# A change to a kernel

A Trainium2 kernel in raw Bass. Each change is traced through the code before it is run; then its result is given, and at the end why.

## The inputs

From the reference program:

~~~python
kernel_name = 'mk_gnn_resnorm_d1_gnn_r8_4a25e2'
_drawn_inputs = setup_inputs
def setup_inputs(seed: int=0):
    np.random.seed(seed)
    _w = jnp.asarray
    def _rec_inputs():
        import jax
        import jax.numpy as jnp
        _gk = jax.random.key(seed)
        x = -0.0005121 + 1.001 * jax.random.normal(jax.random.fold_in(_gk, 1), (12500, 64), jnp.float32)
        src = jax.random.randint(jax.random.fold_in(_gk, 2), (400000,), 0, 12500, jnp.int32)
        dst = jnp.minimum((12500 * jax.random.uniform(jax.random.fold_in(_gk, 3), (400000,)) ** 2.0).astype(jnp.int32), 99999)
        _o = jnp.argsort(dst, stable=True)
        src = src[_o]
        dst = dst[_o]
        edge_attr_64 = -8.16379e-05 + 0.999858 * jax.random.normal(jax.random.fold_in(_gk, 12), (400000, 64), jnp.float32)
        return (x, src, dst, edge_attr_64)
    x, src, dst, edge_attr_64 = _rec_inputs()
    def _L0_gnn_setup():
        import jax, jax.numpy as jnp
        import numpy as np
        N_NODES = 6250
        N_EDGES = 200000
        HID = 64
        key = jax.random.key(seed)
        ks = jax.random.split(key, 8)
        node_feat = jax.random.normal(ks[0], (N_NODES, HID), dtype=jnp.float32)
        edge_feat = jax.random.normal(ks[1], (N_EDGES, HID), dtype=jnp.float32)
        src = jax.random.randint(ks[2], (N_EDGES,), 0, N_NODES, dtype=jnp.int32)
        dst = jax.random.randint(ks[3], (N_EDGES,), 0, N_NODES, dtype=jnp.int32)
        s1 = 1.0 / np.sqrt(HID)
        s2 = 1.0 / np.sqrt(2 * HID)
        W1 = jax.random.uniform(ks[4], (HID, 2 * HID), jnp.float32, -s1, s1)
        b1 = jax.random.uniform(ks[5], (2 * HID,), jnp.float32, -s1, s1)
        W2 = jax.random.uniform(ks[6], (2 * HID, HID), jnp.float32, -s2, s2)
        b2 = jax.random.uniform(ks[7], (HID,), jnp.float32, -s2, s2)
        return {'node_feat': node_feat, 'edge_feat': edge_feat, 'src': src, 'dst': dst, 'W1': W1, 'b1': b1, 'W2': W2, 'b2': b2}
    _L0_gnn_all = _L0_gnn_setup()
    _L0_gnn_in = {k: v for k, v in _L0_gnn_all.items() if k in ('W1', 'b1', 'W2', 'b2')}
    del _L0_gnn_all
    return {'x': x, 'src': src, 'dst': dst, 'edge_attr_64': edge_attr_64, 'L0_gnn_W1': _L0_gnn_in['W1'], 'L0_gnn_b1': _L0_gnn_in['b1'], 'L0_gnn_W2': _L0_gnn_in['W2'], 'L0_gnn_b2': _L0_gnn_in['b2']}
def setup_inputs(seed=0):
    import zlib
    import numpy as np
    out = dict(_drawn_inputs(seed))
    spreads = {}
    factors = {'L0_gnn_b1': 3.143}
    for name, (base, spread) in spreads.items():
        noise = np.random.default_rng([zlib.crc32(name.encode()), seed]).standard_normal(out[name].shape)
        drawn = base * np.exp(spread * noise) if base else spread * noise
        out[name] = jnp.asarray(drawn.astype(out[name].dtype))
    for name, factor in factors.items():
        out[name] = (out[name] * factor).astype(out[name].dtype)
    return out
~~~

## The kernel

This version passes the check below. Parts that the changes do not touch are left out, as marked.

~~~python
import math
import numpy as np
from collections import namedtuple
from contextlib import ExitStack
import concourse.bass as bass
from concourse import mybir
P = 128
LN_EPS = 1e-5
PARTS = 3
TOP = 256
CROWS = 90
SLOT = 12
FINE = 16
RARE = 1e-7
PACE = 7.4
Unit = namedtuple("Unit", "first width nodes block row passes")
Slot = namedtuple("Slot", "group col n width key_cols pieces")
Piece = namedtuple("Piece", "unit at cols opens closes")
def rare_above(mean, cap):
    if mean >= cap:
        return False
    term, total, k = math.exp(-mean + (cap + 1) * math.log(mean) - math.lgamma(cap + 2)), 0.0, cap + 1
    while term > 1e-30:
        total, k = total + term, k + 1
        term *= mean / k
    return total <= RARE
def plan(n_nodes, n_edges, counted, hi):
    before = lambda n: n_edges * math.sqrt(min(n, n_nodes) / n_nodes)
    spread = lambda e: math.sqrt(e * (1 - e / n_edges))
    end = 1
    while before(end) - 5.5 * spread(before(end)) < counted:
        end += 1
    def runs(n, w):
        d, t = before(n + w) - before(n), 1
        while not rare_above(d, P * t - (FINE - 1)):
            t += 1
        return t
    units, windows, n, block, row, made = [], [], 0, 0, 0, 0
    while n < end:
        best = None
        for w, nodes in ((1, 5), (2, 4), (3, 3), (4, 4)):
            ts = [runs(n + k * w, w) for k in range(nodes // w)]
            cost = sum(t * (85 + 86 * w) for t in ts) / nodes
            if best is None or cost < best[0]:
                best = cost, w, nodes, ts
        _, w, nodes, ts = best
        if units and made % P and units[-1].width != w and set(units[-1].passes) == {1} == set(ts):
            w = units[-1].width
            nodes = w * min(-made % P, {1: 5, 2: 2, 3: 1, 4: 1}[w])
            ts = [runs(n + k * w, w) for k in range(nodes // w)]
            assert set(ts) == {1}
        made += sum(ts)
        if row + nodes > P:
            block, row = block + 1, 0
        units.append(Unit(n, w, nodes, block, row, tuple(ts)))
        n, row = n + nodes, row + nodes
    passes = []
    for u, unit in enumerate(units):
        own = [(unit.first + k * unit.width, j) for k, t in enumerate(unit.passes) for j in range(t)]
        for i, (b, j) in enumerate(own):
            passes.append((u, (b - unit.first) * hi, unit.width, i == 0, i + 1 == len(own)))
            windows.append((b, unit.width, j))
    slots, at = [], 0
    while at < len(passes):
        width, n = passes[at][2], 1
        while (at + n < len(passes) and (at + n) % P and passes[at + n][2] == width and n < SLOT
               and (n + 1) * width <= SLOT):
            n += 1
        pieces = []
        for k in range(n):
            u, col, _, first, last = passes[at + k]
            if not pieces or pieces[-1].unit != u:
                pieces.append(Piece(u, k, [], first, False))
            pieces[-1].cols.append(col)
            pieces[-1] = pieces[-1]._replace(closes=last)
        slots.append(Slot(at // P, at % P, n, width, width * hi, pieces))
        at += n
    groups = -(-at // P)
    ranges = []
    for g in range(groups):
        low, high = windows[g * P][0], windows[min(at, g * P + P) - 1][0]
        a = math.floor((before(low) - 5.5 * spread(before(low))) / FINE) - 1
        b = math.ceil((before(high) + 5.5 * spread(before(high))) / FINE) + 1
        ranges.append((max(0, a), min(counted // FINE, b)))
    return units, slots, windows, ranges
def narrow_chunks(n_nodes, n_edges, chunk, wide, most):
    before = lambda n: n_edges * math.sqrt(min(n, n_nodes) / n_nodes)
    count = 0
    while count < most:
        at = chunk * (count + 1)
        node = math.ceil(n_nodes * ((at + 5.5 * math.sqrt(at * (1 - at / n_edges))) / n_edges) ** 2)
        mean = before(node + wide) - before(node + 1)
        tail = mean - chunk
        if tail <= 0 or math.exp(-tail * tail / (2 * mean)) > RARE:
            break
        count += 1
    return count
def in_sixteens(rows):
    return (0, rows // 16 * 16), (rows // 16 * 16, rows)
def within(value, top):
    return value if isinstance(value, int) else value.with_bounds(min_val=0, max_val=top)
def timeline(units, slots, groups, gathered, counted):
    cost = [x.n * (67 + 51 * x.width) + 290 for x in slots]
    S, total = len(slots), sum(cost)
    FIRST, LAST = 45.0, 20.0 + PACE * gathered
    begin, run = [], 0
    for c in cost:
        begin.append(FIRST + (LAST - FIRST) * run / total)
        run += c
    chunk = (LAST - 20.0) / gathered
    gathers_at = [[] for _ in range(S + 1)]
    s = 0
    for g in range(5 * gathered):
        while s < S and begin[s] < 20.0 + chunk * g / 5:
            s += 1
        gathers_at[s].append(divmod(g, 5))
    pairs = [(20.0 + chunk * (k + 2) + 5.0, "gather", k) for k in range(0, gathered - 1, 2)]
    pairs += [(42.0 + (LAST - 42.0) * (i + 1.) / counted, "count", i) for i in range(0, counted - 1, 2)]
    pairs.sort()
    jobs_at = [[] for _ in range(S + 1)]
    s = 0
    for q in range(0, len(pairs), 2):
        while s < S and begin[s] < pairs[min(q + 1, len(pairs) - 1)][0]:
            s += 1
        for k, (_, kind, i) in enumerate(pairs[q:q + 2], q):
            jobs_at[s] += [(2 * k, kind, i), (2 * k + 1, kind, i + 1)]
    kind, i = ("gather", gathered - 1) if gathered % 2 else ("count", counted - 1)
    jobs_at[S].append((2 * len(pairs), kind, i))
    return gathers_at, jobs_at
def build(nc, x, src, dst, edge_attr, w1, b1, w2, b2, out):
    f32, i32, i16, bf16 = mybir.dt.float32, mybir.dt.int32, mybir.dt.int16, mybir.dt.bfloat16
    f16 = mybir.dt.float16
    ALU, ACT, AX = mybir.AluOpType, mybir.ActivationFunctionType, mybir.AxisListType
    N, D = x.shape
    E = src.shape[0]
    HID = w1.shape[1]
    TILES = 5
    CHUNK = P * TILES
    NCH = E // CHUNK
    ROWS = NCH // TILES
    ROW = TILES * CHUNK
    RT = TILES * TILES
    CCH = CROWS * TILES
    GCH = NCH - CCH
    assert NCH % 2 == 1
    COUNTED = CCH * CHUNK
    assert NCH * CHUNK == E and ROWS * TILES == NCH and ROWS <= P
    SHIFT = 6
    WIN = 1 << SHIFT
    NWIN = -(-N // WIN)
    SLIM = WIN // 2
    NARROW_ROWS = narrow_chunks(N, E, CHUNK, SLIM, CCH) // TILES
    width_of = lambda kind, i: SLIM if kind == "count" and (i | 1) < NARROW_ROWS * TILES else WIN
    HI = -(-N // P)
    LOG_P = P.bit_length() - 1
    FH = 8
    FN = FH * P
    FB = N // FN
    FREST = HI - FB * FH
    LAST = N - (HI - 1) * P
    AGG = max(HI * P, N + WIN)
    assert FB % 2 == 0 and FREST == 2 and FREST * P <= 512
    FINES = ROW // FINE
    CFINE = CROWS * FINES
    UNITS, SLOTS, WINDOWS, RANGES = plan(N, E, COUNTED, HI)
    NU, NS, GROUPS = len(UNITS), len(SLOTS), len(RANGES)
    BLOCKS = UNITS[-1].block + 1
    assert UNITS[-1].first + UNITS[-1].nodes <= N and BLOCKS >= 4 and GROUPS <= P
    SPAN = max(b - a for a, b in RANGES)
    REC = 3 * FINE
    RUN = P // FINE
    PAD = max(0, max(RANGES[r // P][1] + RUN * j + RUN for r, (_, _, j) in enumerate(WINDOWS)) - CFINE)
    assert PAD <= 5 * P
    DENSE = [u for u, x in enumerate(UNITS) if max(x.passes) * P > TOP]
    single = lambda g: len({(w, j) for _, w, j in WINDOWS[g * P:g * P + P]}) == 1 and all(
        n - m == w for (m, w, _), (n, _, _) in zip(WINDOWS[g * P:g * P + P], WINDOWS[g * P + 1:g * P + P]))
    LISTED = next(g for g in range(GROUPS) if all(single(k) for k in range(g, GROUPS)))
    LIST = LISTED * P
    EVEN = [(a, b) for a in range(LISTED, GROUPS) for b in range(a + 1, GROUPS + 1)
# ... lines 180 to 182 left out
    BLOCK_UNITS = [[u for u, x in enumerate(UNITS) if x.block == b] for b in range(BLOCKS)]
    BLOCK_ROWS = [sum(UNITS[u].nodes for u in us) for us in BLOCK_UNITS]
    BLOCK_NODE = [UNITS[us[0]].first for us in BLOCK_UNITS]
    UNIT_END = {p.unit: s for s, x in enumerate(SLOTS) for p in x.pieces if p.closes}
    BLOCK_END = [UNIT_END[us[-1]] for us in BLOCK_UNITS]
    PIECES = [(s, k) for s, x in enumerate(SLOTS) for k in range(len(x.pieces))]
    SLOT_PIECES = [sum(len(x.pieces) for x in SLOTS[:s + 1]) for s in range(NS)]
    UNIT_PIECES = {SLOTS[s].pieces[k].unit: n + 1 for n, (s, k) in enumerate(PIECES)}
    EVICTED = []
# ... lines 192 to 196 left out
    EVICTION = {u: (k, i) for k, us in enumerate(EVICTED) for i, u in enumerate(us)}
    GROUP_FIRST = [next(s for s, x in enumerate(SLOTS) if x.group == g) for g in range(GROUPS)]
    GROUP_LAST = [max(s for s, x in enumerate(SLOTS) if x.group == g) for g in range(GROUPS)]
    GATHERS_AT, JOBS_AT = timeline(UNITS, SLOTS, GROUPS, GCH, CCH)
    PLACE = {(kind, i): place for jobs in JOBS_AT for place, kind, i in jobs}
    at_slots = lambda pairs: {s: [g for t, g in pairs if t == s] for s in {t for t, _ in pairs}}
    EARLY_GROUPS = 2
    later = range(EARLY_GROUPS, GROUPS)
    VISITS = [s for s in range(NS) if JOBS_AT[s]]
    TABLE_AT = {g: max([s for s in VISITS if GROUP_FIRST[g] - 11 < s < GROUP_FIRST[g] - 4] + [max(0, GROUP_FIRST[g] - 11)])
                for g in later}
    SEARCH_LOAD = at_slots([(max(0, TABLE_AT[g] - 13), g) for g in later])
    SEARCH = at_slots([(max(0, TABLE_AT[g] - 6), g) for g in later])
    SUBTRACT = at_slots([(max(0, TABLE_AT[g] - 1), g) for g in later])
    TURN_TABLE = at_slots([(TABLE_AT[g], g) for g in later])
    MULTIPLY, ADD_PARTS, TURN_SUMS, ADD_SUMS = {}, {}, {}, {}
# ... lines 213 to 218 left out
        to = min(s0 + n + 3, NS)
        calm = [t for t in range(to, NS) if not any(k in TURN_TABLE for k in range(t, t + 4))]
        to = ([t for t in calm if t in VISITS and t < to + 6] + calm[:1] + [NS])[0]
        TURN_SUMS.setdefault(to, []).append(b)
        ADD_SUMS.setdefault(min(to + 3, NS), []).append(b)
    XC = PARTS * D + 1
    LAG = 4
    assert all(JOBS_AT[s][0][0] % LAG == 0 for s in VISITS)
    OSLOTS = 4
    RING = 3
    TABLES = 3
    GSLOTS, XSLOTS, CSLOTS = 5, 5, 6
# ... lines 231 to 236 left out
    record_dram = nc.dram_tensor("edge_records", (CFINE + PAD, REC), i16, kind="Internal").ap()
    most_dram = nc.dram_tensor("fine_most", (CFINE,), i16, kind="Internal").ap()
    chunk_dram = nc.dram_tensor("chunk_rows", (2, NCH), i32, kind="Internal").ap()
    with ExitStack() as ctx:
        def sb(name, shape, dt=f32):
            return ctx.enter_context(nc.sbuf_tensor(name, shape, dt))
        def sem(name):
            return ctx.enter_context(nc.semaphore(name))
# ... lines 245 to 261 left out
        gmsg = sb("gmsg", [P, GSLOTS * TILES * D])
        xmsg = sb("xmsg", [P, XSLOTS * TILES * D])
        onehot = [sb(f"onehot{s}", [P, 2 * TILES * WIN]) for s in range(OSLOTS)]
        oh_lo = [sb(f"oh_lo{k}", [P, SLOT * P], bf16) for k in range(RING)]
# ... lines 266 to 283 left out
        w1_sb = sb("w1_sb", [P, HID])
        w2_sb = sb("w2_sb", [HID, D])
        b1_sb = sb("b1_sb", [HID, 1])
        b2_all = sb("b2_all", [P, D])
        eps = sb("eps", [P, 1])
        less_top = sb("less_top", [P, 1])
        zero = sb("zero", [P, 1])
        below_half = sb("below_half", [P, 1])
        ones_f = sb("ones_f", [P, 1])
        signs = sb("signs", [P, 3])
        signs_row = sb("signs_row", [1, 4])
        redo_i = sb("redo_i", [1, 1], i32)
        extra_row, least_row = (counts[0][0:1, 2 * k * NCH:2 * (k + 1) * NCH].bitcast(i32) for k in range(2))
        dst_i, src_i, rel = (lists[0:ROWS, k * ROW:(k + 1) * ROW] for k in range(3))
        dst_i, src_i = dst_i.bitcast(i32), src_i.bitcast(i32)
        stage = x_parts[0:ROWS, 0:HI * PARTS * D].bitcast(f32)
        src_f, hi = stage[:, 0:ROW], stage[0:CROWS, ROW:2 * ROW]
        record_out = counts[0][0:CROWS, 0:FINES * REC].bitcast(f32).rearrange("t (b k) -> t b k", k=REC // 2)
        pad_out = onehot[0][:, 0:5 * REC // 2]
        node_list, run_list = (counts[1][0:1, k * LIST:(k + 1) * LIST].bitcast(i16) for k in range(2))
        assert 2 * LIST <= HI * P - 2 * D and LISTED <= ROWS
        list_i = [onehot[1][0:LISTED, k * P // 2:(k + 1) * P // 2].bitcast(i16) for k in range(2)]
        list_f = [onehot[1][0:LISTED, (k + 1) * P:(k + 2) * P] for k in range(2)]
        XH = HI // 2
        x_all = counts[1][:, :].bitcast(f32)
        assert HI * P == 2 * HI * D
        x_half = [x_all[:, h * XH * D:(h + 1) * XH * D] for h in range(2)]
        x_cols = x_parts[:, :].rearrange("p (h c) -> p h c", c=XC)
        x_part = lambda h, k: x_cols[:, h * XH:(h + 1) * XH, k * D:(k + 1) * D]
        arena = x_parts[:, 0:HI * PARTS * D].bitcast(f32)
        hid = [arena[:, FN * k:FN * (k + 1)] for k in range(2)]
        view = lambda k: arena[:, 2 * FN + FH * D * k:2 * FN + FH * D * (k + 1)].rearrange("p (h f) -> p h f", h=FH)
        res, cen, sq, outb, x_res = ([view(2 * m + k) for k in range(2)] for m in range(5))
        assert 2 * FN + 10 * FH * D <= HI * PARTS * D // 2
        tot, var, std, rstd = ([keys[k][:, m * FH:(m + 1) * FH] for k in range(2)] for m in range(4))
        win_start = oh_lo[0][:, 0:2 * NWIN].bitcast(f32)
        counted_ps = ctx.enter_context(nc.psum_tensor("counted_ps", [P, 2048], f32))
        count_ps = [counted_ps[:, 1024 * k:1024 * k + 1024] for k in range(2)]
        unit_ps = [counted_ps[:, 512 * (k % 2 * 2 + i):512 * (k % 2 * 2 + i) + 512] for k, i in EVICTION.values()]
        chunk_ps = [ctx.enter_context(nc.psum_tensor(f"chunk_ps{k}", [P, 512], f32)) for k in range(2)]
        iota_ps = chunk_ps[1]
        key_pairs, lo_pairs, node_ps = iota_ps[:, 0:2 * HI], iota_ps[:, 2 * HI:2 * HI + P // 2], iota_ps[:, 384:384 + WIN]
        key_ps, lo_ps = key_pairs.bitcast(f16), lo_pairs.bitcast(f16)
        pair_ps = [chunk_ps[0][:, WIN * k:WIN * (k + 1)] for k in range(2)]
        sums_ps = ctx.enter_context(nc.psum_tensor("sums_ps", [P, 512], f32))
        turn_ps = ctx.enter_context(nc.psum_tensor("turn_ps", [P, 512], f32))
        consts_made, lists_made, idents_made = sem("consts_made"), sem("lists_made"), sem("idents_made")
        evens_made = sem("evens_made")
        dst_in, src_in, weights_in, x_in = sem("dst_in"), sem("src_in"), sem("weights_in"), sem("x_in")
        lists_moved, list_read, list_turned, list_kept = (sem("lists_moved"), sem("list_read"), sem("list_turned"),
                                                          sem("list_kept"))
        step, most_made, rel_made, records_made, chunk_made = (sem("step"), sem("most_made"), sem("rel_made"),
                                                               sem("records_made"), sem("chunk_made"))
        src_copied, src_scaled, wide_seen = sem("src_copied"), sem("src_scaled"), sem("wide_seen")
        turned = {n: sem(f"turned_{n}") for n in ("idx", "rel")}
        taken = {n: sem(f"taken_{n}") for n in ("idx", "rel")}
        most_out, records_out, chunk_out_done, chunk_rows_in = (sem("most_out"), sem("records_out"), sem("chunk_out_done"),
                                                                sem("chunk_rows_in"))
        x_pad, x_ones = sem("x_pad"), sem("x_ones")
        parted = [[sem(f"parted{h}_{k}") for k in range(PARTS)] for h in range(2)]
        rest = [sem("rest0"), sem("rest1")]
        biased = sem("biased")
        agg_zeroed, degrees_zeroed, over_zeroed = sem("agg_zeroed"), sem("degrees_zeroed"), sem("over_zeroed")
        most_in = [sem("most_in0"), sem("most_in1")]
        searched, run_ready = sem("searched"), sem("run_ready")
        records_in = [sem("records_in0"), sem("records_in1")]
        keys_ready, tables_turned, tables_copied = sem("keys_ready"), sem("tables_turned"), sem("tables_copied")
        slot_made, piece_used, iotas_set = sem("slot_made"), sem("piece_used"), sem("iotas_set")
        unit_kept, unit_checked = sem("unit_kept"), sem("unit_checked")
        block_summed, sums_copied, sums_turned = sem("block_summed"), sem("sums_copied"), sem("sums_turned")
        degrees_kept, parts_added = sem("degrees_kept"), sem("parts_added")
        cin = [sem(f"cin{s}") for s in range(CSLOTS)]
        gin = [sem(f"gin{s}") for s in range(GSLOTS)]
        gathered = [sem(f"gathered{s}") for s in range(XSLOTS)]
        marked, summed, added = sem("marked"), sem("summed"), sem("added")
        signs_made, signs_summed, redo_step, redo_known = (sem("signs_made"), sem("signs_summed"), sem("redo_step"),
                                                           sem("redo_known"))
        redo_in, redo_gathered, redo_marked = sem("redo_in"), sem("redo_gathered"), sem("redo_marked")
        redo_summed, redo_added = sem("redo_summed"), sem("redo_added")
        redo_done, redo_iota = sem("redo_done"), sem("redo_iota")
        x_res_in = [sem("x_res_in0"), sem("x_res_in1")]
        (hid_summed, hid_ready, y_summed, res_ready, tot_ready, cen_ready, sq_ready, var_ready, std_ready, rstd_ready,
         out_ready) = (sem(n) for n in ("hid_summed", "hid_ready", "y_summed", "res_ready", "tot_ready", "cen_ready",
                                        "sq_ready", "var_ready", "std_ready", "rstd_ready", "out_ready"))
        stored = [sem("stored0"), sem("stored1")]
        block = ctx.enter_context(nc.Block())
        in_chunk = lambda a: a.rearrange("t (s p j) -> t s j p", s=TILES, j=TILES)
        TURNED = {"idx": (in_chunk(src_f), [count_ps[0][:, 0:512], count_ps[0][:, 512:1024]], 4),
                  "rel": (in_chunk(rel), [chunk_ps[0], sums_ps], 4)}
        def turns(name):
            _, banks, per = TURNED[name]
            for g, k in enumerate(range(0, RT, per)):
                n = min(per, RT - k)
                yield k, n, banks[g % 2][:, 0:n * ROWS].rearrange("p (k t) -> p k t", k=n)
        NTURNS = {name: len(list(turns(name))) for name in TURNED}
        ADDED = {}
        half_of = lambda key: key[1] % 2 if key[0] == "chunk" else 0
        for s in range(NS + 1):
            for place, _, _ in JOBS_AT[s]:
                if place >= LAG:
                    ADDED["chunk", place - LAG] = len(ADDED) + 1
            if s == NS:
                for place in range(NCH - LAG, NCH):
                    ADDED["chunk", place] = len(ADDED) + 1
            for b in ADD_SUMS.get(s, []):
                ADDED["block", b] = len(ADDED) + 1
        ALL_ADDED = len(ADDED)
        assert ALL_ADDED == NCH + BLOCKS
        ADDED_BEFORE, latest = {}, [0, 0]
        for key, number in ADDED.items():
            ADDED_BEFORE[key], latest[half_of(key)] = latest[half_of(key)], number
        LISTS = 0
        runs_of = []
        for r, (b, w, j) in enumerate(WINDOWS):
            if j == 0:
                t = 1
                while r + t < len(WINDOWS) and WINDOWS[r + t][2] == t:
                    t += 1
                if r >= LIST:
                    break
                if runs_of and runs_of[-1][2:] == (w, t):
                    runs_of[-1] = runs_of[-1][0], runs_of[-1][1] + 1, w, t
                else:
                    runs_of.append((r, 1, w, t))
        NLISTS, EVENS = 2 * len(runs_of), len(EVEN) + 1
        CONSTS = 10
        assert sum(n * t for _, n, _, t in runs_of) == LIST
        @block.sync
        def _(sp):
            for to, of, done in ((src_i, src_v, src_in), (dst_i, dst_v, dst_in)):
                for a, b in in_sixteens(ROWS):
                    sp.dma_start(to[a:b, :], of[a:b, :]).then_inc(done, 16)
            def load_gathered(k):
                s = k % GSLOTS
                sp.dma_start(gmsg[:, s * TILES * D:(s + 1) * TILES * D], edge_v[CCH + k]).then_inc(gin[s], 16)
            def load_counted(i):
                s = i % CSLOTS
                sp.dma_start(cmsg[:, s * TILES * D:(s + 1) * TILES * D], edge_v[i]).then_inc(cin[s], 16)
            def load_most(g):
                a, b = RANGES[g]
                if g >= 2:
                    sp.wait_ge(searched, g - 1)
                sp.dma_start(most_b[g % 2][:, 0:b - a],
                             most_dram[a:b].rearrange("(o n) -> o n", o=1).broadcast_to([P, b - a])).then_inc(most_in[g % 2], 16)
            sp.wait_ge(consts_made, 1)
            sp.dma_start(record_dram[CFINE:CFINE + PAD, :].rearrange("(a b) k -> a (b k)", b=1),
                         pad_out[0:PAD, 0:REC // 2].bitcast(i16)).then_inc(records_out, 16)
# ... lines 431 to 467 left out
                        sp.wait_ge(summed, place + 1)
                        if kind == "gather":
                            load_gathered(after)
                        else:
                            load_counted(after)
            def load_x(b, k):
                sp.dma_start(x_res[k], x_v[:, bass.ds(within(b * FH, (FB - 1) * FH), FH), :]).then_inc(x_res_in[k], 16)
            sp.wait_ge(block_summed, BLOCKS)
            load_x(0, 0)
            load_x(1, 1)
            sp.wait_ge(redo_known, 1)
            redo = sp.value_load(redo_i[0:1, 0:1], min_val=0, max_val=1)
            sp.wait_ge(chunk_out_done, 16)
            with sp.If(0 < redo):
                for k, row in enumerate((extra_row, least_row)):
                    sp.dma_start(row, chunk_dram[k:k + 1, :]).then_inc(chunk_rows_in, 16)
                with sp.Fori(1, NCH + 1) as after:
                    c = (after - 1).with_bounds(min_val=0, max_val=NCH - 1)
                    sp.wait_ge(redo_done, after)
                    sp.dma_start(gmsg[:, 0:TILES * D], edge_v[c]).then_inc(redo_in, 16)
                    sp.dma_start(idx_redo[:, :], src_c[c]).then_inc(redo_in, 16)
            def store(b, k):
                sp.wait_ge(out_ready, b + 1)
                sp.dma_start(out_v[:, bass.ds(within(b * FH, (FB - 1) * FH), FH), :], outb[k]).then_inc(stored[k], 16)
            with sp.Fori(0, FB - 2, 2) as b:
                for k in range(2):
                    sp.wait_ge(res_ready, b + (k + 1))
                    load_x(b + (k + 2), k)
                    store(b + k, k)
            sp.wait_ge(res_ready, FB - 1)
            sp.dma_start(x_res[0][:, 0, :], x_v[:, HI - 2, :]).then_inc(x_res_in[0], 16)
            sp.dma_start(x_res[0][0:LAST, 1, :], x[(HI - 1) * P:, :]).then_inc(x_res_in[0], 16)
            store(FB - 2, 0)
            store(FB - 1, 1)
            sp.wait_ge(out_ready, FB + 1)
            sp.dma_start(out_v[:, HI - 2, :], outb[0][:, 0, :]).then_inc(stored[0], 16)
            sp.dma_start(out[(HI - 1) * P:, :], outb[0][0:LAST, 1, :]).then_inc(stored[0], 16)
            sp.wait_ge(stored[0], 16 * (FB // 2 + 2))
            sp.wait_ge(stored[1], 16 * (FB // 2))
        @block.gpsimd
        def _(pool):
            nc.gpsimd.memset(pad_out, 1.0e7).then_inc(consts_made, 1)
            nc.gpsimd.memset(ident[:, :], 0.0).then_inc(idents_made, 1)
            pool.wait_ge(idents_made, 1)
            nc.gpsimd.affine_select(out=ident[:, :], in_=ident[:, :], compare_op=ALU.not_equal, fill=1.0, base=0,
                                    pattern=[[-1, P]], channel_multiplier=1).then_inc(idents_made, 1)
            def iota(to, pattern, base, done, by_row=0):
                nc.gpsimd.iota(to, pattern=pattern, base=base, channel_multiplier=by_row,
                               allow_small_or_imprecise_dtypes=True).then_inc(done, 1)
            nc.gpsimd.memset(zeros_b[:, :], 0.0).then_inc(consts_made, 1)
            nc.gpsimd.memset(below_half[:, :], -(P - 1) / (2.0 * P)).then_inc(consts_made, 1)
            iota(iota_row[:, :], [[1, WIN]], 0, consts_made)
            iota(iota_key[:, :], [[1, 4 * HI]], 1, consts_made)
            iota(iota_lo[:, :], [[1, P]], 0, consts_made)
            nc.gpsimd.memset(ones_b[:, :], 1.0).then_inc(consts_made, 1)
            nc.gpsimd.memset(eps[:, :], LN_EPS).then_inc(consts_made, 1)
            nc.gpsimd.memset(less_top[:, :], -float(TOP)).then_inc(consts_made, 1)
            nc.gpsimd.memset(zero[:, :], 0.0).then_inc(consts_made, 1)
            for r, n, w, t in runs_of:
                iota(node_list[:, r:r + n * t], [[w, n], [0, t]], WINDOWS[r][0], lists_made)
                iota(run_list[:, r:r + n * t], [[0, n], [RUN, t]], 0, lists_made)
            for a, b in EVEN:
                iota(node_t[:, a:b], [[P * WINDOWS[a * P][1], b - a]], WINDOWS[a * P][0], evens_made, WINDOWS[a * P][1])
            nc.gpsimd.memset(run_t[:, LISTED:], 0.0).then_inc(evens_made, 1)
            nc.gpsimd.memset(ones_f[:, :], 1.0).then_inc(signs_made, 1)
            nc.gpsimd.memset(signs[:, :], 0.0).then_inc(signs_made, 1)
            nc.gpsimd.memset(degrees[:, :], 0.0).then_inc(degrees_zeroed, 1)
            nc.gpsimd.memset(over[:, len(DENSE):], 0.0).then_inc(over_zeroed, 1)
            nc.gpsimd.memset(x_all[:, (HI - 1) * D:], 0.0).then_inc(x_pad, 1)
            def gather(k, j):
                t = k % XSLOTS
                if j == 0 and k >= XSLOTS:
                    pool.wait_ge(summed, PLACE["gather", k - XSLOTS] + 1)
                at, of = t * TILES + j, k * TILES + j
                pool.indirect_dma_start(xmsg[:, at * D:(at + 1) * D], None, x,
                                        bass.IndirectOffsetOnAxis(ap=idx_t[:, of:of + 1], axis=0)
                                        ).then_inc(gathered[t], 16)
            def load_records(g):
                pool.wait_ge(run_ready, g + 1)
                pool.wait_ge(records_out, 48)
                if g >= 2:
                    pool.wait_ge(tables_turned, g - 1)
                pool.indirect_dma_start(records[g % 2][:, :], None, record_dram,
                                        bass.IndirectOffsetOnAxis(ap=run_at[g % 2][:, 0:1], axis=0)
                                        ).then_inc(records_in[g % 2], 16)
            pool.wait_ge(taken["idx"], NTURNS["idx"])
            for s in range(NS + 1):
                for g in SEARCH.get(s - 3, []):
                    load_records(g)
                for k, j in GATHERS_AT[s]:
                    gather(k, j)
                    if (k, j) == (2, 4):
                        for g in range(EARLY_GROUPS):
                            load_records(g)
            pool.wait_ge(redo_known, 1)
            redo = pool.value_load(redo_i[0:1, 0:1], min_val=0, max_val=1)
            with pool.If(0 < redo):
                nc.gpsimd.iota(win_start, pattern=[[WIN, NWIN]], base=0, channel_multiplier=0,
                               allow_small_or_imprecise_dtypes=True).then_inc(redo_iota, 1)
                with pool.Fori(32, 32 * NCH + 1, 32) as due:
                    pool.wait_ge(consts_made, CONSTS)
                    pool.wait_ge(redo_in, due)
                    for j in range(TILES):
                        pool.indirect_dma_start(gmsg[:, j * D:(j + 1) * D], None, x,
                                                bass.IndirectOffsetOnAxis(ap=idx_redo[:, j:j + 1], axis=0),
                                                compute_op=ALU.add).then_inc(redo_gathered, 16)
            def normalize(b, k, n=FH, first=False):
                pool.wait_ge(rstd_ready, b + 1)
                if not first:
                    pool.wait_ge(stored[k], b * 8 - 8 * k)
                nc.gpsimd.tensor_tensor(outb[k][:, 0:n, :], cen[k][:, 0:n, :],
                                        rstd[k][:, 0:n].unsqueeze(2).broadcast_to([P, n, D]),
                                        ALU.mult).then_inc(out_ready, 1)
            def bias(b, k, n=FH):
                pool.wait_ge(x_res_in[k], b * 8 + (16 - 8 * k) if n == FH else b * 8 + 32)
                nc.gpsimd.tensor_tensor(x_res[k][:, 0:n, :], x_res[k][:, 0:n, :],
                                        b2_all[:, :].unsqueeze(1).broadcast_to([P, n, D]), ALU.add).then_inc(biased, 1)
            pool.wait_ge(weights_in, 80)
            bias(0, 0)
            bias(1, 1)
            bias(2, 0)
            normalize(0, 0, first=True)
            bias(3, 1)
            normalize(1, 1, first=True)
            with pool.Fori(2, FB - 2, 2) as b:
                for k in range(2):
                    bias(b + (k + 2), k)
                    normalize(b + k, k)
            bias(FB, 0, FREST)
            normalize(FB - 2, 0)
            normalize(FB - 1, 1)
            normalize(FB, 0, FREST)
        @block.scalar
        def _(act):
            act.wait_ge(consts_made, CONSTS)
            nc.scalar.copy(lists[:, 3 * ROW:], zeros_b[:, 0:1].broadcast_to([P, AGG - 3 * ROW])).then_inc(agg_zeroed, 1)
            act.wait_ge(src_in, 32)
            nc.scalar.activation(hi, src_i[0:CROWS, :], ACT.Identity, bias=below_half[0:CROWS, 0:1],
                                 scale=1.0 / P).then_inc(src_scaled, 1)
            nc.scalar.copy(src_f, src_i).then_inc(src_copied, 1)
            def part(h, k):
                if k == 0:
                    act.wait_ge(x_in, 32)
                else:
                    act.wait_ge(rest[h], k)
                nc.scalar.copy(x_part(h, k),
                               x_half[h].rearrange("p (h f) -> p h f", h=XH)).then_inc(parted[h][k], 1)
            for g, (k, n, ps) in enumerate(turns("idx")):
                act.wait_ge(turned["idx"], g + 1)
                nc.scalar.copy(idx_t[:, :].rearrange("p (t k) -> p k t", k=RT)[:, k:k + n, :],
# ... lines 618 to 625 left out
            def copy_tables(g):
                act.wait_ge(tables_turned, g + 1)
                if g >= TABLES:
                    act.wait_ge(slot_made, GROUP_LAST[g - TABLES] + 1)
                nc.scalar.activation(tables[g % TABLES][:, :, :], turn_ps[:, 0:2 * P].unsqueeze(2).broadcast_to([P, 2 * P, 2]),
                                     ACT.Relu, bias=zero[:, 0:1]).then_inc(tables_copied, 1)
# ... lines 632 to 660 left out
            def keep_degrees(b):
                n = BLOCK_ROWS[b]
                act.wait_ge(block_summed, b + 1)
                if b == 0:
                    act.wait_ge(degrees_zeroed, 1)
                nc.scalar.copy(degrees[0:n, b:b + 1], sums_ps[0:n, XC - 1:XC]).then_inc(degrees_kept, 1)
# ... lines 667 to 680 left out
            def relu(b, k, n=FH, first=False):
                act.wait_ge(hid_summed, b + 1)
                if not first:
                    act.wait_ge(y_summed, b - 1)
                nc.scalar.activation(hid[k][:, 0:n * P], count_ps[k][:, 0:n * P], ACT.Relu,
                                     bias=b1_sb[:, 0:1]).then_inc(hid_ready, 1)
            def square(b, k, n=FH):
                act.wait_ge(cen_ready, b + 1)
                nc.scalar.activation(sq[k][:, 0:n, :], cen[k][:, 0:n, :], ACT.Square).then_inc(sq_ready, 1)
            def root(b, k, n=FH):
                act.wait_ge(var_ready, b + 1)
                nc.scalar.activation(std[k][:, 0:n], var[k][:, 0:n], ACT.Sqrt, bias=eps[:, 0:1],
                                     scale=1.0 / D).then_inc(std_ready, 1)
# ... lines 694 to 708 left out
        def _(dve):
            chain = [0]
            def link(ins):
                chain[0] += 1
                ins.then_inc(step, 1)
                dve.wait_ge(step, chain[0])
# ... lines 715 to 739 left out
            def search(g):
                a, b = RANGES[g]
                dve.wait_ge(most_in[g % 2], 16 * (g // 2 + 1))
                nc.vector.tensor_scalar(less_b[:, 0:b - a], most_b[g % 2][:, 0:b - a], node_t[:, g:g + 1], 0.0, ALU.is_lt,
                                        ALU.add, accum_out=found[g % 2][:, 0:1]).then_inc(searched, 1)
                dve.wait_ge(searched, g + 1)
                if g >= 2:
                    dve.wait_ge(records_in[g % 2], 16 * (g // 2))
                nc.vector.scalar_tensor_tensor(out=run_at[g % 2][:, :], in0=found[g % 2][:, :], scalar=float(a),
                                               in1=run_t[:, g:g + 1], op0=ALU.add, op1=ALU.add).then_inc(run_ready, 1)
            def subtract(g):
                dve.wait_ge(records_in[g % 2], 16 * (g // 2 + 1))
                if g >= 2:
                    dve.wait_ge(tables_turned, g - 1)
                low = records[g % 2][:, :].bitcast(f16).rearrange("p (b k) -> p b k", k=REC)[:, :, 2 * FINE:REC]
                nc.vector.tensor_copy(lows[g % 2][:, :].rearrange("p (b e) -> p b e", e=FINE), low).then_inc(keys_ready, 1)
                of = records[g % 2][:, :].bitcast(f32).rearrange("p (b k) -> p b k", k=REC // 2)[:, :, 0:FINE]
                nc.vector.tensor_scalar(keys[g % 2][:, :].rearrange("p (b e) -> p b e", e=FINE), of, node_key[:, g:g + 1],
                                        float(8 * HI), ALU.subtract, ALU.min).then_inc(keys_ready, 1)
# ... lines 759 to 782 left out
            def mark(pair):
                (place, kind, i), n = pair[0], len(pair) * TILES
                c, w = i if kind == "count" else CCH + i, width_of(kind, i)
                if place >= 2 * OSLOTS:
                    dve.wait_ge(summed, place - 2 * OSLOTS + 2)
                nc.vector.tensor_tensor(
                    onehot[place // 2 % OSLOTS][:, 0:n * w].rearrange("p (j n) -> p j n", j=n),
                    node_ps[:, 0:w].unsqueeze(1).broadcast_to([P, n, w]),
                    rel_t[:, c * TILES:c * TILES + n].unsqueeze(2).broadcast_to([P, n, w]),
                    ALU.is_equal).then_inc(marked, 1)
            JOB = {place: (kind, i) for jobs in JOBS_AT for place, kind, i in jobs}
            at_regs = {kind: [[dve.alloc_register(f"at_{kind}{h}{k}") for k in range(TILES)] for h in range(2)]
                       for kind in ("gather", "count")}
            def load_offsets(quad):
                for _, kind, i in quad:
                    if i % TILES == 0:
                        row = (i if kind == "count" else CCH + i) // TILES
                        dve.load(at_regs[kind][i // TILES % 2], chunk_out[row:row + 1, 1, :])
            def add(place):
                kind, i = JOB[place]
                at = dve.snap(at_regs[kind][i // TILES % 2][i % TILES], min_val=0, max_val=N - 1)
                before = ADDED_BEFORE["chunk", place]
                dve.wait_ge(summed, min(place | 3, NCH - 1) + 1)
                if before:
                    dve.wait_ge(added, before)
                w = width_of(kind, i)
                to = halves[place % 2][:, bass.ds(at, w)]
                nc.vector.tensor_tensor(to, to, pair_ps[place // 2 % 2][place % 2 * D:(place % 2 + 1) * D, 0:w],
                                        ALU.add).then_inc(added, 1)
            def add_parts(b):
                n = BLOCK_ROWS[b]
                part = lambda k: sums_ps[0:n, k * D:(k + 1) * D]
                dve.wait_ge(block_summed, b + 1)
                dve.wait_ge(degrees_kept, b + 1)
                if b:
                    dve.wait_ge(sums_turned, b)
                nc.vector.tensor_copy(sums[0:n, :], part(0)).then_inc(parts_added, 1)
                dve.wait_ge(parts_added, 2 * b + 1)
                nc.vector.tensor_tensor(sums[0:n, :], sums[0:n, :], part(1), ALU.add).then_inc(parts_added, 1)
                dve.wait_ge(parts_added, 2 * b + 2)
                nc.vector.tensor_tensor(sums[0:n, :], sums[0:n, :], part(2), ALU.add).then_inc(sums_copied, 1)
            def add_sums(b):
                n, first = BLOCK_ROWS[b], BLOCK_NODE[b]
                dve.wait_ge(sums_turned, b + 1)
                if ADDED_BEFORE["block", b]:
                    dve.wait_ge(added, ADDED_BEFORE["block", b])
                to = halves[0][:, first:first + n]
                nc.vector.tensor_tensor(to, to, turn_ps[0:D, 256:256 + n], ALU.add).then_inc(added, 1)
# ... lines 831 to 846 left out
            def take_part(h, k):
                dve.wait_ge(parted[h][k], 1)
                left = x_half[h].rearrange("p (h f) -> p h f", h=XH)
                nc.vector.tensor_tensor(left, left, x_part(h, k), ALU.subtract).then_inc(rest[h], 1)
# ... lines 851 to 923 left out
            def center(b, k, n=FH):
                dve.wait_ge(y_summed, b + 1)
                dve.wait_ge(biased, b + 1)
                y = chunk_ps[k][:, 0:n * D].rearrange("p (h f) -> p h f", h=n)
                nc.vector.tensor_tensor(res[k][:, 0:n, :], y, x_res[k][:, 0:n, :], ALU.add).then_inc(res_ready, 1)
                dve.wait_ge(res_ready, b + 1)
                nc.vector.tensor_reduce(tot[k][:, 0:n], res[k][:, 0:n, :], axis=AX.X, op=ALU.add).then_inc(tot_ready, 1)
                dve.wait_ge(tot_ready, b + 1)
                nc.vector.scalar_tensor_tensor(
                    out=cen[k][:, 0:n, :], in0=tot[k][:, 0:n].unsqueeze(2).broadcast_to([P, n, D]),
                    scalar=-1.0 / D, in1=res[k][:, 0:n, :], op0=ALU.mult, op1=ALU.add).then_inc(cen_ready, 1)
            def variance(b, k, n=FH):
                dve.wait_ge(sq_ready, b + 1)
                nc.vector.tensor_reduce(var[k][:, 0:n], sq[k][:, 0:n, :], axis=AX.X, op=ALU.add).then_inc(var_ready, 1)
            def invert(b, k, n=FH):
                dve.wait_ge(std_ready, b + 1)
                nc.vector.reciprocal(rstd[k][:, 0:n], std[k][:, 0:n]).then_inc(rstd_ready, 1)
            def recenter(b, k, n=FH):
                dve.wait_ge(out_ready, b - 1)
                center(b, k, n)
            center(0, 0)
            center(1, 1)
            with dve.Fori(0, FB - 2, 2) as b:
                for k in range(2):
                    variance(b + k, k)
                    invert(b + k, k)
                    recenter(b + (k + 2), k)
            variance(FB - 2, 0)
            invert(FB - 2, 0)
            recenter(FB, 0, FREST)
            variance(FB - 1, 1)
            invert(FB - 1, 1)
            variance(FB, 0, FREST)
            invert(FB, 0, FREST)
        @block.tensor
        def _(pe):
            pe.wait_ge(idents_made, 2)
            def turn(name):
                flat, _, _ = TURNED[name]
                for g, (k, n, ps) in enumerate(turns(name)):
                    if g >= 2:
                        pe.wait_ge(taken[name], g - 1)
                    for i in range(n):
                        s, j = divmod(k + i, TILES)
                        tr = nc.tensor.transpose(ps[:, i, :], flat[0:ROWS, s, j, :], ident[0:ROWS, 0:ROWS])
                    tr.then_inc(turned[name], 1)
            pe.wait_ge(src_copied, 1)
            turn("idx")
            pe.wait_ge(list_read, 2)
            for k in range(2):
                tr = nc.tensor.transpose(turn_ps[:, k * P:k * P + LISTED], list_f[k], ident[0:LISTED, 0:LISTED])
            tr.then_inc(list_turned, 1)
            pe.wait_ge(rel_made, 1)
            turn("rel")
            pe.wait_ge(list_kept, 3)
            def turn_table(g, added_sums=0):
                pe.wait_ge(keys_ready, 2 * g + 2)
                pe.wait_ge(idents_made, 3)
                if g:
                    pe.wait_ge(tables_copied, g)
                if added_sums:
                    pe.wait_ge(added, added_sums)
                nc.tensor.transpose(turn_ps[:, 0:P], keys[g % 2][:, :], ident[:, :])
                nc.tensor.matmul(turn_ps[:, P:2 * P], lows[g % 2][:, :], ident_h[:, :], start=True, stop=True).then_inc(tables_turned, 1)
            for g in range(EARLY_GROUPS):
                turn_table(g)
            pe.wait_ge(taken["rel"], NTURNS["rel"])
            pe.wait_ge(taken["idx"], NTURNS["idx"])
            def rows_of(place, kind, i):
                if kind == "count":
                    s = i % CSLOTS
                    pe.wait_ge(cin[s], 16 * (i // CSLOTS + 1))
                    return [cmsg[:, s * TILES * D:(s + 1) * TILES * D]]
                s, t = i % GSLOTS, i % XSLOTS
                pe.wait_ge(gin[s], 16 * (i // GSLOTS + 1))
                pe.wait_ge(gathered[t], 16 * TILES * (i // XSLOTS + 1))
                return [gmsg[:, s * TILES * D:(s + 1) * TILES * D], xmsg[:, t * TILES * D:(t + 1) * TILES * D]]
            def products(pair):
                first = pair[0][0]
                if first >= 4 and first % 4 == 0:
                    pe.wait_ge(added, ADDED["chunk", first - 1])
                pe.wait_ge(marked, first // 2 + 1)
                rows = [rows_of(*job) for job in pair]
                steps = [[(of, j) for of in parts for j in range(TILES)] for parts in rows]
                for n in range(max(len(x) for x in steps)):
                    for half, (place, kind, i) in enumerate(pair):
                        if n < len(steps[half]):
                            (of, j), w = steps[half][n], width_of(kind, i)
                            mm = nc.tensor.matmul(pair_ps[place // 2 % 2][half * D:(half + 1) * D, 0:w], of[:, j * D:(j + 1) * D],
                                                  onehot[place // 2 % OSLOTS][:, (half * TILES + j) * w:(half * TILES + j + 1) * w], start=(n == 0),
                                                  stop=(n + 1 == len(steps[half])))
                mm.then_inc(summed, len(pair))
            def count_piece(s, k):
                slot, piece = SLOTS[s], SLOTS[s].pieces[k]
                if k == 0:
                    pe.wait_ge(slot_made, s + 1)
                u = piece.unit
                eviction, bank = EVICTION[u]
                if piece.opens and not bank and eviction >= 2:
                    pe.wait_ge(unit_kept, eviction - 1)
                    for v in EVICTED[eviction - 2]:
                        if v in DENSE:
                            pe.wait_ge(unit_checked, DENSE.index(v) + 1)
                for i, col in enumerate(piece.cols):
                    n = piece.at + i
                    mm = nc.tensor.matmul(unit_ps[u][:, col:col + slot.key_cols],
                                          oh_lo[s % RING][:, n * P:(n + 1) * P],
                                          oh_key[s % RING][:, n * slot.key_cols:(n + 1) * slot.key_cols],
                                          start=(piece.opens and i == 0), stop=False, skip_group_check=True)
                mm.then_inc(piece_used, 1)
            def multiply(b, h0, h1):
                n = BLOCK_ROWS[b]
                if h0 == 0:
                    for h in range(2):
                        pe.wait_ge(parted[h][PARTS - 1], 1)
                    pe.wait_ge(x_ones, 1)
                    pe.wait_ge(unit_kept, EVICTION[BLOCK_UNITS[b][-1]][0] + 1)
                    if b:
                        pe.wait_ge(sums_copied, b)
                        pe.wait_ge(degrees_kept, b)
                for h in range(h0, h1):
                    mm = nc.tensor.matmul(sums_ps[0:n, 0:XC], counts[b % 2][:, h * P:h * P + n],
                                          x_parts[:, h * XC:(h + 1) * XC], start=(h == 0), stop=(h == HI - 1))
                if h1 == HI:
                    mm.then_inc(block_summed, 1)
            def turn_sums(b, tables_due):
                n = BLOCK_ROWS[b]
                pe.wait_ge(sums_copied, b + 1)
                pe.wait_ge(tables_copied, tables_due)
                if b:
                    pe.wait_ge(added, ADDED["block", b - 1])
                nc.tensor.matmul(turn_ps[0:D, 256:256 + n], sums[0:n, :], ident[0:n, 0:n], start=True, stop=True).then_inc(sums_turned, 1)
            tables_due, last_turned = EARLY_GROUPS, None
            for s in range(NS + 1):
                for k in range(0, len(JOBS_AT[s]), 2):
                    products(JOBS_AT[s][k:k + 2])
                late = {b for b, _, _ in MULTIPLY.get(s, [])}
                for b in TURN_SUMS.get(s, []):
                    if b not in late:
                        turn_sums(b, tables_due)
                        last_turned = b
                for g in TURN_TABLE.get(s, []):
                    turn_table(g, 0 if last_turned is None else ADDED["block", last_turned])
                    tables_due = g + 1
                parts = len(SLOTS[s].pieces) if s < NS else 1
                for k in range(parts):
                    if s < NS:
                        count_piece(s, k)
                    for b, h0, h1 in MULTIPLY.get(s, []):
                        if h0 + (h1 - h0) * k // parts < h0 + (h1 - h0) * (k + 1) // parts:
                            multiply(b, h0 + (h1 - h0) * k // parts, h0 + (h1 - h0) * (k + 1) // parts)
                for b in TURN_SUMS.get(s, []):
                    if b in late:
                        turn_sums(b, tables_due)
            pe.wait_ge(weights_in, 80)
# ... lines 1079 to 1102 left out
            def hidden(b, k, n=FH, first=False):
                if not first:
                    pe.wait_ge(hid_ready, b - 1)
                for o in range(0, n * P, 512):
                    m = min(512, n * P - o)
                    mm = nc.tensor.matmul(count_ps[k][:, o:o + m], w1_sb[:, :], lists[:, bass.ds(within(b * FN + o, AGG - m), m)],
                                          start=True, stop=True)
                mm.then_inc(hid_summed, 1)
            def project(b, k, n=FH, first=False):
                pe.wait_ge(hid_ready, b + 1)
                if not first:
                    pe.wait_ge(res_ready, b - 1)
                for i in range(n):
                    mm = nc.tensor.matmul(chunk_ps[k][:, i * D:(i + 1) * D], hid[k][:, i * P:(i + 1) * P], w2_sb[:, :],
                                          start=(i == 0), stop=(i == n - 1), skip_group_check=True)
                mm.then_inc(y_summed, 1)
# ... lines 1119 to 1132 left out
INPUTS = ["x", "src", "dst", "edge_attr_64", "L0_gnn_W1", "L0_gnn_b1", "L0_gnn_W2", "L0_gnn_b2"]
def kernel(**inputs):
# ... lines 1135 to 1138 left out
    for name in INPUTS:
        a = np.ascontiguousarray(inputs[name])
        arrays[f"in_{name}"] = a
        args.append(nc.dram_tensor(f"in_{name}", a.shape, mybir.dt.from_np(a.dtype), kind="ExternalInput").ap())
    shape = inputs["x"].shape
    args.append(nc.dram_tensor("out_nodes", shape, mybir.dt.float32, kind="ExternalOutput").ap())
# ... lines 1145 to 1148 left out
~~~

## The check

Each version is built for the chip and then run in the instruction-level simulator with its race detector on. The run must end, and the outputs must be finite and agree with the reference within bounds. A version can fail by a data race, a semaphore race, a deadlock, NaN or inf, wrong values, a read of memory that it has not written, or a refusal by the build. The simulator fills memory that was never written with NaN and refuses most reads of bytes that still belong to an earlier tile.

## Change 1, to the kernel above

~~~diff
--- before.py
+++ after.py
@@ -13,6 +13,7 @@
 FINE = 16
 RARE = 1e-7
 PACE = 7.4
+IN_FLIGHT = 3
 Unit = namedtuple("Unit", "first width nodes block row passes")
 Slot = namedtuple("Slot", "group col n width key_cols pieces")
 Piece = namedtuple("Piece", "unit at cols opens closes")
@@ -354,7 +355,7 @@
         degrees_kept, parts_added = sem("degrees_kept"), sem("parts_added")
         cin = [sem(f"cin{s}") for s in range(CSLOTS)]
         gin = [sem(f"gin{s}") for s in range(GSLOTS)]
-        gathered = [sem(f"gathered{s}") for s in range(XSLOTS)]
+        landed = [sem(f"landed{f}") for f in range(IN_FLIGHT)]
         marked, summed, added = sem("marked"), sem("summed"), sem("added")
         signs_made, signs_summed, redo_step, redo_known = (sem("signs_made"), sem("signs_summed"), sem("redo_step"),
                                                            sem("redo_known"))
@@ -538,10 +539,13 @@
                 t = k % XSLOTS
                 if j == 0 and k >= XSLOTS:
                     pool.wait_ge(summed, PLACE["gather", k - XSLOTS] + 1)
+                q = k * TILES + j
+                if q >= IN_FLIGHT:
+                    pool.wait_ge(landed[q % IN_FLIGHT], 16 * (q // IN_FLIGHT))
                 at, of = t * TILES + j, k * TILES + j
                 pool.indirect_dma_start(xmsg[:, at * D:(at + 1) * D], None, x,
                                         bass.IndirectOffsetOnAxis(ap=idx_t[:, of:of + 1], axis=0)
-                                        ).then_inc(gathered[t], 16)
+                                        ).then_inc(landed[q % IN_FLIGHT], 16)
             def load_records(g):
                 pool.wait_ge(run_ready, g + 1)
                 pool.wait_ge(records_out, 48)
@@ -996,7 +1000,9 @@
                     return [cmsg[:, s * TILES * D:(s + 1) * TILES * D]]
                 s, t = i % GSLOTS, i % XSLOTS
                 pe.wait_ge(gin[s], 16 * (i // GSLOTS + 1))
-                pe.wait_ge(gathered[t], 16 * TILES * (i // XSLOTS + 1))
+                last = i * TILES + TILES - 1
+                for f in range(IN_FLIGHT):
+                    pe.wait_ge(landed[f], 16 * ((last - f) // IN_FLIGHT + 1))
                 return [gmsg[:, s * TILES * D:(s + 1) * TILES * D], xmsg[:, t * TILES * D:(t + 1) * TILES * D]]
             def products(pair):
                 first = pair[0][0]
~~~

### Trace

1. Hunks in order.
 - Hunk 1 adds the module constant `IN_FLIGHT = 3`.
 - Hunk 2 replaces five semaphores `gathered0..4` by three, `landed0..2`.
 - Hunk 3, in `gather(k, j)` on the GpSimd queue, numbers the DMAs `q = 5k + j`, adds a wait on `landed[q % 3]` and moves the increment there. The destination in `xmsg` and the index column of `idx_t` stay.
 - Hunk 4, in `rows_of` on TensorE, replaces one wait on `gathered[t]` by three waits on `landed[f]`.

2. Sizes. `CHUNK` = 128*5 = 640, `NCH` = 400000/640 = 625, `CCH` = 90*5 = 450 and `GCH` = 175. There are 875 gathers, q = 0..874. `timeline` makes `divmod(g, 5)` for g in `range(5 * gathered)`, so (k, j) comes in rising order and q rises by one per call. Part of `timeline` is said to be left out, but its printed gather loop is complete.

3. First trips on GpSimd. q = 0, 1, 2 issue with no new wait and add 16 to landed[0], [1], [2]. q = 3 waits `landed[0]` >= 16*(3//3) = 16, which only q = 0 can supply. q = 4 waits landed[1] >= 16. q = 5 (k=1, j=0) waits landed[2] >= 16. q = 6 waits landed[0] >= 32, supplied by q = 0 and 3. The wait stands before the increment of the same DMA, so no instruction waits for itself.

4. Can partial increments of two DMAs together meet a threshold? The Trainium skill's DMA page warns of this: two DMAs in flight on one semaphore can fill each other's count, and only the full 16 means all data landed. Here DMA q is issued only after landed[q%3] has reached 16*(q//3), the sum of all its predecessors on that semaphore. At most one DMA per semaphore is therefore in flight, and a value of 16c means exactly the first c finished. This closes with `pool.wait_ge(landed[q % IN_FLIGHT], 16 * (q // IN_FLIGHT))`.

5. Does TensorE wait for enough? For i = 0, last = 4. f=0 gives 4//3+1 = 2 (q 0, 3), f=1 gives 3//3+1 = 2 (q 1, 4), and f=2 gives 2//3+1 = 1 (q 2), five in all. For i = 1, last = 9: f=0 gives 4 (0, 3, 6, 9), f=1 gives 3, f=2 gives 3, ten in all. For i = 100, last = 504: f=0 gives 169, f=1 gives 168, f=2 gives 168, total 505. For i = 174, last = 874: 292 + 292 + 291 = 875. No threshold exceeds what is issued, and none leaves out a DMA of chunk i. The read of `xmsg` slot t is fully covered.

6. Slot reuse. Chunk k = 5 writes slot 0 at q = 25..29. `pool.wait_ge(summed, PLACE["gather", 0] + 1)` still stands before j = 0, and later j follow it in the queue. The matmuls that read chunk 0 raise `summed` after TensorE has waited for q 0..4. Both the earlier reads and the earlier writes of slot 0 are ordered before the new write.

7. Can the added waits close a cycle? A landed wait depends only on a DMA already issued, and such a DMA waits for nothing more. GpSimd's other waits in `gather` and `load_records` (`summed`, `run_ready`, `records_out`, `tables_turned`) keep their places. If q = 14 is delayed by q = 11, q = 11 still finishes by itself, after which `load_records(0)` and `load_records(1)` follow as before. TensorE asks only for chunks up to i, never for a later gather to be issued. No new edge runs from TensorE back to GpSimd.

8. A semaphore race: could a later increment overtake a TensorE wait? The threshold 16c is first reached by the c-th DMA's increments; later ones only raise it, nothing printed clears it, and both waiters use `wait_ge`. The largest value is 292*16 = 4672, far below the 20000 that `redo_in` is built to reach in the redo loop, so no new magnitude appears.

9. Names and operands. No printed line still indexes the removed list; `redo_gathered` is a separate semaphore. A stale use in a left-out line cannot be excluded but is not supposed. `last`, `f` and `q` are local to their functions. The DMA remains an indirect one from GpSimd with an increment of 16, and `xmsg` writes the same columns. Two fewer semaphores are claimed.

10. Weighing. The riskiest new access is TensorE's read of `xmsg` under semaphores shared across chunks. It is closed by the one-in-flight wait of step 4 together with the three counts of step 5. Neither a race nor a cycle was found, and the arithmetic on data is unchanged. The forecast is a pass.

Verdict before the run: it passes the check (chance of passing: 95 in 100).

### Result

The version passed the check. It also gave the right result on a Trainium2 chip.

## Why change 1 passed

A near version failed with a semaphore race:

~~~text
SemaphoreRace: Pool (I-1563) waits for semaphore $172 gathered0 >= 16, which can be met by Pool (I-1554) (incremented it to 16) and also by Pool (I-1560) (incremented it to 48): on hardware the wait may pass after either.
~~~

From that version to this one:

~~~diff
--- before.py
+++ after.py
@@ -356,5 +356,5 @@
         cin = [sem(f"cin{s}") for s in range(CSLOTS)]
         gin = [sem(f"gin{s}") for s in range(GSLOTS)]
-        gathered = [sem(f"gathered{s}") for s in range(XSLOTS)]
+        landed = [sem(f"landed{f}") for f in range(IN_FLIGHT)]
         marked, summed, added = sem("marked"), sem("summed"), sem("added")
         signs_made, signs_summed, redo_step, redo_known = (sem("signs_made"), sem("signs_summed"), sem("redo_step"),
@@ -540,12 +540,11 @@
                 if j == 0 and k >= XSLOTS:
                     pool.wait_ge(summed, PLACE["gather", k - XSLOTS] + 1)
-                late = k * TILES + j - IN_FLIGHT
-                if late >= 0:
-                    c, done = divmod(late, TILES)
-                    pool.wait_ge(gathered[c % XSLOTS], 16 * (c // XSLOTS * TILES + done + 1))
+                q = k * TILES + j
+                if q >= IN_FLIGHT:
+                    pool.wait_ge(landed[q % IN_FLIGHT], 16 * (q // IN_FLIGHT))
                 at, of = t * TILES + j, k * TILES + j
                 pool.indirect_dma_start(xmsg[:, at * D:(at + 1) * D], None, x,
                                         bass.IndirectOffsetOnAxis(ap=idx_t[:, of:of + 1], axis=0)
-                                        ).then_inc(gathered[t], 16)
+                                        ).then_inc(landed[q % IN_FLIGHT], 16)
             def load_records(g):
                 pool.wait_ge(run_ready, g + 1)
@@ -1002,5 +1001,7 @@
                 s, t = i % GSLOTS, i % XSLOTS
                 pe.wait_ge(gin[s], 16 * (i // GSLOTS + 1))
-                pe.wait_ge(gathered[t], 16 * TILES * (i // XSLOTS + 1))
+                last = i * TILES + TILES - 1
+                for f in range(IN_FLIGHT):
+                    pe.wait_ge(landed[f], 16 * ((last - f) // IN_FLIGHT + 1))
                 return [gmsg[:, s * TILES * D:(s + 1) * TILES * D], xmsg[:, t * TILES * D:(t + 1) * TILES * D]]
             def products(pair):
~~~

The easiest break is the new throttle wait on the Pool queue, because a DMA's 16 increments come separately from up to 16 SDMA engines. In the near version q = 0, 1, 2 all raised `gathered[t]` with t = 0 before q = 3 waited for 16. That is the message's pair: `gathered0 >= 16` can be met by the increment to 16 or by the one to 48. On a chip, the early increments of three DMAs could together reach 16 while q = 0 has not landed.

This version gives q the semaphore `landed[q % IN_FLIGHT]`, and before issuing it runs `pool.wait_ge(landed[q % IN_FLIGHT], 16 * (q // IN_FLIGHT))`. That threshold is the sum of every earlier DMA on that semaphore, so at most one is in flight on each. A count of 16c then means exactly the first c landed.

TensorE's three waits add up to 5(i + 1) DMAs: 2 + 2 + 1 for i = 0 and 292 + 292 + 291 = 875 for i = 174. They cover every write of the `xmsg` slot. The deciding rule, one semaphore per in-flight slot and only the full count proves landing, is in the Trainium skill's DMA page; the message reports the same ambiguity.

The trace in hindsight. Step 4 decided it: the one-in-flight wait makes every threshold unambiguous. Step 5 completes it with counts that recount correctly (5, 10, 505, 875), and steps 6 and 7 rightly close slot reuse and a cycle. Step 2 has one false remark: the listing marks no line of `timeline` as left out, and prints the function whole; its conclusion about the order of the gathers stands. Step 9 left open whether an unprinted line still used the removed list; the clean build and run settle that. The chip run agrees with the trace but does not by itself prove the ordering.

To carry over. When a throttle on DMAs in flight is added, check that every increment a wait's threshold does not count is ordered after that wait or after the increments it counts, so that no other outstanding DMA can fill the count. Then recount the consumer's thresholds over the new semaphores for the first and last chunk.
